# A change to a kernel

A Trainium2 kernel in Tile. Each change is traced through the code before it is run; then its result is given, and at the end why.

## The inputs

From the reference program:

~~~python
kernel_name = 'mk_macaron_d1_jaxref_r4_919c31'
_drawn_inputs = setup_inputs
def setup_inputs(seed: int=0):
    np.random.seed(seed)
    _w = jnp.asarray
    def _L0_attn_setup():
        import jax, jax.numpy as jnp
        import numpy as np
        THETA = 10000.0
        def _rope(x, cos, sin):
            xr = x.reshape(*x.shape[:-1], -1, 2)
            x0, x1 = (xr[..., 0], xr[..., 1])
            o0 = x0 * cos - x1 * sin
            o1 = x0 * sin + x1 * cos
            return jnp.stack([o0, o1], axis=-1).reshape(x.shape)
        key = jax.random.key(seed)
        ks = jax.random.split(key, 7)
        B, S, D = (4, 512, 256)
        sd = 1.0 / np.sqrt(D)
        return {'x': jax.random.normal(ks[0], (B, S, D), dtype=jnp.float32), 'wq_w': jax.random.normal(ks[1], (D, D), dtype=jnp.float32) * sd, 'wq_b': jax.random.normal(ks[2], (D,), dtype=jnp.float32) * 0.01, 'wk_w': jax.random.normal(ks[3], (D, D), dtype=jnp.float32) * sd, 'wk_b': jax.random.normal(ks[4], (D,), dtype=jnp.float32) * 0.01, 'wv_w': jax.random.normal(ks[5], (D, D), dtype=jnp.float32) * sd, 'wv_b': jax.random.normal(ks[6], (D,), dtype=jnp.float32) * 0.01}
    _L0_attn_in = _L0_attn_setup()
    def _L0_ffn_setup():
        import jax, jax.numpy as jnp
        import numpy as np
        DIM = 256
        HIDDEN = 768
        SCALE = 1.0 / 127.0
        def _dequant(w_int, dtype):
            return w_int.astype(dtype) * jnp.asarray(SCALE, dtype)
        key = jax.random.key(seed)
        k_x, k_g, k_u, k_d = jax.random.split(key, 4)
        x = jax.random.normal(k_x, (4, 512, DIM), dtype=jnp.float32)
        w_gate = jax.random.randint(k_g, (HIDDEN, DIM), -127, 128, dtype=jnp.int32)
        w_up = jax.random.randint(k_u, (HIDDEN, DIM), -127, 128, dtype=jnp.int32)
        w_down = jax.random.randint(k_d, (DIM, HIDDEN), -127, 128, dtype=jnp.int32)
        return {'x': x, 'w_gate': w_gate, 'w_up': w_up, 'w_down': w_down}
    _L0_ffn_in = _L0_ffn_setup()
    _d = {'L0_attn_x': _L0_attn_in['x'], 'L0_attn_wq_w': _L0_attn_in['wq_w'], 'L0_attn_wq_b': _L0_attn_in['wq_b'], 'L0_attn_wk_w': _L0_attn_in['wk_w'], 'L0_attn_wk_b': _L0_attn_in['wk_b'], 'L0_attn_wv_w': _L0_attn_in['wv_w'], 'L0_attn_wv_b': _L0_attn_in['wv_b'], 'L0_ffn_w_gate': _L0_ffn_in['w_gate'], 'L0_ffn_w_up': _L0_ffn_in['w_up'], 'L0_ffn_w_down': _L0_ffn_in['w_down']}
    _x0 = _d['L0_attn_x']
    _d['L0_attn_x'] = jax.random.normal(jax.random.fold_in(jax.random.key(seed), 1), (16, 512, 256), dtype=_x0.dtype)
    del _x0
    return _d
def setup_inputs(seed=0):
    import zlib
    import numpy as np
    out = dict(_drawn_inputs(seed))
    spreads = {}
    factors = {'L0_attn_wq_w': 22.76,
     'L0_attn_wq_b': 200.0,
     'L0_attn_wk_w': 22.744,
     'L0_attn_wk_b': 200.0,
     'L0_attn_wv_w': 22.726,
     'L0_attn_wv_b': 200.0}
    for name, (base, spread) in spreads.items():
        noise = np.random.default_rng([zlib.crc32(name.encode()), seed]).standard_normal(out[name].shape)
        drawn = base * np.exp(spread * noise) if base else spread * noise
        out[name] = jnp.asarray(drawn.astype(out[name].dtype))
    for name, factor in factors.items():
        out[name] = (out[name] * factor).astype(out[name].dtype)
    return out
~~~

## The kernel

This version passes the check below.

~~~python
from contextlib import ExitStack
import numpy as np
import concourse.bass as bass
import concourse.tile as tile
from concourse import mybir
from concourse.masks import make_identity
from concourse._compat import with_exitstack
F32 = mybir.dt.float32
F32R = mybir.dt.float32r
I32 = mybir.dt.int32
AF = mybir.ActivationFunctionType
ALU = mybir.AluOpType
AX = mybir.AxisListType
P = 128
Q = 32
NQ = P // Q
B, S, D = 16, 512, 256
HID = 768
NC = S // P
KD = D // P
NH = HID // P
EPS = 1e-5
WSCALE = 1.0 / 127.0
DOWN = 0.5 * WSCALE * WSCALE
QSCALE = 1.0 / 16.0
THETA = 10000.0
EXACT = 4096.0
LAG = 2
@with_exitstack
def macaron_kernel(ctx: ExitStack, tc: tile.TileContext, x, wq, wk, wv, bq, bk, bv, wg, wu, wd, cos, sin, out):
    nc = tc.nc
    const = ctx.enter_context(tc.tile_pool(name="const", bufs=1))
    stat = ctx.enter_context(tc.tile_pool(name="stat", bufs=3))
    scratch = ctx.enter_context(tc.tile_pool(name="scratch", bufs=2, space=bass.MemoryType.DRAM))
    ps_mm = ctx.enter_context(tc.tile_pool(name="ps_mm", bufs=4, space=bass.MemoryType.PSUM))
    ps_tr = ctx.enter_context(tc.tile_pool(name="ps_tr", bufs=2, space=bass.MemoryType.PSUM))
    ps_acc = ctx.enter_context(tc.tile_pool(name="ps_acc", bufs=2, space=bass.MemoryType.PSUM))
    xs = [const.tile([P, NC, D], F32, name=f"x{b}") for b in range(B)]
    wr = {
        "g": const.tile([P, KD, HID], F32R, name="wg_r"),
        "u": const.tile([P, KD, HID], F32R, name="wu_r"),
        "d": const.tile([P, NH, D], F32R, name="wd_r"),
    }
    wq_sb = const.tile([P, KD, 2, P], F32, name="wq_sb")
    wk_sb = const.tile([P, KD, 2, P], F32, name="wk_sb")
    wv_sb = const.tile([P, KD, D], F32, name="wv_sb")
    bq_sb = const.tile([P, 2], F32, name="bq_sb")
    bk_sb = const.tile([P, 2], F32, name="bk_sb")
    bv_sb = const.tile([P, D], F32, name="bv_sb")
    cos_sb = const.tile([P, S], F32, name="cos_sb")
    sin_sb = const.tile([P, S], F32, name="sin_sb")
    weights = {
        "g": wg.rearrange("(k p) h -> p k h", p=P),
        "u": wu.rearrange("(k p) h -> p k h", p=P),
        "d": wd.rearrange("(k p) d -> p k d", p=P),
    }
    def load_x(b):
        nc.sync.dma_start(out=xs[b], in_=x[b].rearrange("(p c) d -> p c d", c=NC))
    order = ExitStack()
    order.enter_context(tc.manual_schedule())
    stage = ExitStack()
    staged = stage.enter_context(tc.tile_pool(name="staged", bufs=1))
    wi = {w: staged.tile(list(wr[w].shape), I32, name=f"w{w}_i") for w in "gud"}
    load_x(0)
    for w in "gud":
        nc.sync.dma_start(out=wi[w], in_=weights[w])
    for b in range(1, 4):
        load_x(b)
    eps = const.tile([P, 1], F32, name="eps")
    nc.gpsimd.memset(eps, EPS)
    one = const.tile([P, 1], F32, name="one")
    nc.gpsimd.memset(one, 1.0)
    root = stat.tile([P, 1], F32, name="root", bufs=1)
    nc.scalar.activation(root, eps, AF.Sqrt)
    ident = const.tile([P, P], F32, name="ident")
    make_identity(nc, ident)
    stages = [(phase, b) for phase in range(3) for b in range(B)]
    class Norm:
        def __init__(self, i, pool):
            self.x = xs[stages[i][1]]
            self.mv = stat.tile([P, NC, 2], F32, name="mv")
            self.rstd = stat.tile([P, NC], F32, name="rstd")
            self.shift = stat.tile([P, NC], F32, name="shift")
            self.pool, self.z = pool, None
        def measure(self, tiles):
            found = []
            for c in tiles:
                found.append(stat.tile([P, 6], F32, name="st", bufs=4))
                nc.vector.bn_stats(found[-1], self.x[:, c, :])
            for c, st in zip(tiles, found):
                nc.vector.bn_aggr(self.mv[:, c, :], st)
        def root(self):
            nc.scalar.activation(self.rstd, self.mv[:, :, 1], AF.Sqrt, bias=eps, scale=1.0)
            nc.vector.reciprocal(self.rstd, self.rstd)
        def newton(self):
            rstd = self.rstd
            var = stat.tile([P, NC], F32, name="var")
            nc.gpsimd.tensor_scalar(var, self.mv[:, :, 1], EPS, None, ALU.add)
            nc.gpsimd.tensor_scalar(rstd.bitcast(I32), var.bitcast(I32), -0.5, float(0x5F3759DF), ALU.mult, ALU.add)
            for _ in range(3):
                t = stat.tile([P, NC], F32, name="newton")
                nc.gpsimd.tensor_tensor(t, rstd, rstd, ALU.mult)
                nc.gpsimd.tensor_tensor(t, t, var, ALU.mult)
                nc.gpsimd.tensor_scalar(t, t, -0.5, 1.5, ALU.mult, ALU.add)
                nc.gpsimd.tensor_tensor(rstd, rstd, t, ALU.mult)
        def shifts(self):
            nc.gpsimd.tensor_scalar(self.shift, self.mv[:, :, 0], -1.0, None, ALU.mult)
            nc.gpsimd.tensor_tensor(self.shift, self.shift, self.rstd, ALU.mult)
        def norm(self, tiles):
            if self.z is None:
                self.z = self.pool.tile([P, NC, D], F32, name="z", bufs=1)
            for c in tiles:
                nc.scalar.activation(
                    self.z[:, c, :],
                    self.x[:, c, :],
                    AF.Identity,
                    bias=self.shift[:, c : c + 1],
                    scale=self.rstd[:, c : c + 1],
                )
    def by_tile(t):
        return t.rearrange("p (a c j) -> p c a j", c=NC, j=Q)
    def tiled(t):
        return t.rearrange("p (c a j) -> p c a j", a=NQ, j=Q)
    TURNED = [P, NQ, KD, NC * Q]
    def turned_on_tensor(z, k):
        tr = ps_tr.tile([P, S], F32, name="tr")
        for c in range(NC):
            nc.tensor.transpose(tr[:, bass.ts(c, P)], z[:, c, bass.ts(k, P)], ident)
        return tr
    def chunk(t, k):
        return t[:, :, k, :].rearrange("p a (c j) -> p c a j", j=Q)
    first = Norm(0, staged)
    first.measure(range(NC))
    first.root()
    first.shifts()
    first.norm(range(NC))
    high0 = const.tile(TURNED, F32R, name="high0")
    low0 = const.tile(TURNED, F32R, name="low0")
    large = stat.tile([P, 3], F32, name="large", bufs=1)
    for n, w in enumerate("gud"):
        nc.vector.tensor_reduce(
            large[:, n : n + 1], wi[w], AX.XY, ALU.max, apply_absolute_value=True
        )
    turns = [turned_on_tensor(first.z, k) for k in range(KD)]
    nc.scalar.copy(wr["g"], wi["g"])
    for k, tr in enumerate(turns):
        nc.scalar.copy(chunk(high0, k), tiled(tr))
    nc.scalar.copy(wr["u"], wi["u"])
    over = stat.tile([P, 3], F32, name="over", bufs=1)
    nc.vector.tensor_scalar(over, large, EXACT, None, ALU.is_gt)
    count = ps_acc.tile([1, 3], F32, name="acc")
    nc.tensor.matmul(count, one, over, start=True, stop=True)
    def low(k):
        nc.vector.tensor_tensor(chunk(low0, k), tiled(turns[k]), chunk(high0.bitcast(F32), k), ALU.subtract)
    low(0)
    found = stat.tile([1, 1], F32, name="found", bufs=1)
    nc.vector.tensor_reduce(found, count, AX.X, ALU.add)
    flag = stat.tile([1, 1], I32, name="flag", bufs=1)
    nc.vector.tensor_copy(flag, found)
    low(1)
    nc.scalar.copy(wr["d"], wi["d"])
    order.close()
    general = nc.values_load(flag, min_val=0, max_val=3 * P)
    stage.close()
    def layers(exact, work, att):
        constants = [
            (wq_sb, wq.rearrange("(k p) t e -> p k t e", p=P)),
            (wk_sb, wk.rearrange("(k p) t e -> p k t e", p=P)),
            (wv_sb, wv.rearrange("(k p) e -> p k e", p=P)),
            (bq_sb, bq.rearrange("(i t) -> i t", t=2)),
            (bk_sb, bk.rearrange("(i t) -> i t", t=2)),
            (bv_sb, bv.rearrange("(o d) -> o d", o=1).to_broadcast([P, D])),
            (cos_sb, cos),
            (sin_sb, sin),
        ]
        def load(i):
            if i + 4 < B:
                load_x(i + 4)
            if i < len(constants):
                nc.sync.dma_start(out=constants[i][0], in_=constants[i][1])
            if i == len(constants):
                nc.gpsimd.tensor_scalar(wq_sb, wq_sb, QSCALE, None, ALU.mult)
                nc.gpsimd.tensor_scalar(bq_sb, bq_sb, QSCALE, None, ALU.mult)
        if exact:
            wf = wr
        else:
            wf = {}
            for w in "gud":
                whole = att.tile(list(wr[w].shape), I32, name=f"w{w}_w", bufs=1)
                nc.sync.dma_start(out=whole, in_=weights[w])
                wf[w] = whole.bitcast(F32)
                nc.vector.tensor_copy(wf[w], whole)
        def planes(source, pool, shape, name, bufs, engine, seen=lambda t: t):
            if not exact:
                whole = pool.tile(shape, F32, name=f"{name}_w", tag=f"{name}_h", bufs=bufs)
                nc.scalar.copy(seen(whole), source)
                return [whole], lambda: None
            high = pool.tile(shape, F32R, name=f"{name}_h", tag=f"{name}_h", bufs=bufs)
            nc.scalar.copy(seen(high), source)
            low = pool.tile(shape, F32R, name=f"{name}_l", tag=f"{name}_l", bufs=bufs)
            return [high, low], lambda: engine.tensor_tensor(
                seen(low), source, seen(high.bitcast(F32)), ALU.subtract
            )
        norms, ready = {}, {}
        def measure(i, tiles):
            if i < len(stages):
                if i not in norms:
                    norms[i] = Norm(i, work)
                norms[i].measure(tiles)
        def newton(i):
            if i < len(stages):
                norms[i].newton()
                norms[i].shifts()
        def norm(i, tiles):
            if i < len(stages):
                norms[i].norm(tiles)
        def moved(name, blocks, shape, bufs):
            spread = scratch.tile([P, NQ, shape[1] * shape[2] * shape[3] // NQ], F32, name=f"{name}_d")
            nc.sync.dma_start(out=spread, in_=blocks)
            into = work.tile(shape, F32, name=name, bufs=bufs)
            for q in range(NQ):
                nc.sync.dma_start(
                    out=into[q * Q : (q + 1) * Q].rearrange("p a k f -> p a (k f)"),
                    in_=spread[:, q, :].rearrange("(a i) f -> i a f", i=Q),
                )
            return into
        def turn(i):
            if i >= len(stages):
                return
            z = norms.pop(i).z.rearrange("p c (k q i) -> p c k q i", q=NQ, i=Q)
            blocks = work.tile([P, NQ, KD, NC, Q], F32, name="blocks", bufs=1)
            for k in range(KD):
                nc.vector.transpose(
                    blocks[:, :, k, :, :].rearrange("p q c j -> p c q j"), z[:, :, k, :, :]
                )
            ready[i] = moved("zT", blocks.rearrange("p q k c j -> p q (k c j)"), TURNED, 2)
        def split(i):
            if i < len(stages) and stages[i][0] != 1:
                ready[i], rest = planes(ready[i], work, TURNED, "zT", 2, nc.gpsimd)
                rest()
        def product(ps, weight, tiles, start, stop):
            for n, t in enumerate(tiles):
                nc.tensor.matmul(
                    ps, weight, t, start=start and n == 0, stop=stop and n == len(tiles) - 1
                )
        def finish(i, half, acc, last):
            _, b = stages[i]
            x_half = xs[b][:, 2 * half : 2 * half + 2, :]
            nc.vector.scalar_tensor_tensor(x_half, acc, DOWN, x_half, ALU.mult, ALU.add)
            if last:
                nc.sync.dma_start(
                    out=out[b].rearrange("(p c) d -> p c d", c=NC)[:, 2 * half : 2 * half + 2, :], in_=x_half
                )
        behind = []
        def down_step(n):
            while len(behind) > n:
                behind.pop(0)()
        def ffn(i, last, beside):
            zT = ready.pop(i)
            accs = []
            def down(h, tiles):
                if not accs:
                    accs.extend(ps_acc.tile([P, 2, D], F32, name="acc") for _ in range(NC // 2))
                halves = [range(NC)] if h < NH - 1 else [(0, 1), (2, 3)]
                for half, tiles_of in enumerate(halves):
                    for n, t in enumerate(tiles):
                        for c in tiles_of:
                            nc.tensor.matmul(
                                accs[c // 2][:, c % 2, :],
                                t[:, bass.ts(c, P)],
                                wf["d"][:, h, :],
                                start=h == 0 and n == 0 and c % 2 == 0,
                                stop=h == NH - 1 and n == len(tiles) - 1,
                                skip_group_check=True,
                            )
                    if h == NH - 1:
                        finish(i, half, accs[half], last)
            for h in range(NH):
                gate = ps_mm.tile([P, S], F32, name="mm")
                up = ps_mm.tile([P, S], F32, name="mm")
                for ps, w in ((gate, "g"), (up, "u")):
                    for k in range(KD):
                        product(ps, wf[w][:, k, bass.ts(h, P)], [t[:, :, k, :] for t in zT], k == 0, k == KD - 1)
                act = work.tile([P, S], F32, name="act", bufs=2)
                nc.scalar.activation(act, gate, AF.Silu, scale=WSCALE)
                hid = ps_tr.tile([P, S], F32, name="tr")
                nc.vector.tensor_tensor(hid, act, up, ALU.mult)
                down_step(LAG - 1)
                beside(h)
                tiles, rest = planes(by_tile(hid), work, [P, S], "hT", 5, nc.vector, tiled)
                rest()
                behind.append(lambda h=h, tiles=tiles: down(h, tiles))
                beside(h + 0.5)
        def steady(i, within=None):
            first = i == 2 * B
            split_at = {1: 4, 2 * B: 4, 2 * B + 1: 3}.get(i, 1)
            def beside(h):
                if h == 0:
                    if first:
                        measure(i + 2, range(NC))
                        newton(i + 2)
                    else:
                        measure(i + 3, (0, 1))
                    load(i)
                if h == 1 and first:
                    measure(i + 3, (0, 1))
                if h == split_at:
                    split(i + 1)
                if h == 2:
                    measure(i + 3, (2, 3))
                    newton(i + 3)
                    if i == 1:
                        norm(i + 2, range(NC))
                if h == 3 and first:
                    norm(i + 2, range(NC))
                if h == (4 if first else 3):
                    turn(i + 2)
                if h == 3.5 and within:
                    within()
                if h == 4 and not first:
                    norm(i + 3, (0, 1))
                if h == 5:
                    norm(i + 3, range(NC) if first else (2, 3))
            return beside
        def opening(h):
            if h == 0:
                load(0)
            elif h == 1:
                measure(2, range(NC))
                newton(2)
                norm(1, range(NC))
            elif h == 3:
                measure(3, range(NC))
                newton(3)
            elif h in (2.5, 3.5):
                k = int(h) - 2
                tr = turned_on_tensor(norms[1].z, k)
                if k == 0 and exact:
                    ready[1] = [work.tile(TURNED, F32R, name=f"zT_{n}", tag=f"zT_{n}") for n in "hl"]
                elif k == 0:
                    ready[1] = [work.tile(TURNED, F32, name="zT_w", tag="zT_h")]
                nc.scalar.copy(chunk(ready[1][0], k), tiled(tr))
                if exact:
                    high, low = ready[1]
                    nc.vector.tensor_tensor(chunk(low, k), tiled(tr), chunk(high.bitcast(F32), k), ALU.subtract)
            elif h == 4:
                norm(2, range(NC))
            elif h == 5:
                turn(2)
        def queries_keys(i):
            zT = ready[i]
            rotated = []
            for w, bias, name, tag in ((wq_sb, bq_sb, "q", "zT_h"), (wk_sb, bk_sb, "k", "zT_l")):
                pair = []
                for t in range(2):
                    ps = ps_mm.tile([P, S], F32, name="mm")
                    for k in range(KD):
                        nc.tensor.matmul(
                            ps, w[:, k, t, :], zT[:, :, k, :], start=(k == 0), stop=(k == KD - 1)
                        )
                    ts = []
                    for table, tname in ((cos_sb, "c"), (sin_sb, "s")):
                        r = work.tile([P, S], F32, name=f"r{t}{tname}", tag="rope", bufs=6 if exact else 4)
                        nc.vector.scalar_tensor_tensor(
                            r, ps, bias[:, t : t + 1], table, ALU.add, ALU.mult
                        )
                        ts.append(r)
                    pair.append(ts)
                (ec, es), (oc, os_) = pair
                rot = work.tile([P, 2, S], F32, name=f"{name}rot", tag=tag)
                nc.gpsimd.tensor_tensor(rot[:, 0, :], ec, os_, ALU.subtract)
                nc.gpsimd.tensor_tensor(rot[:, 1, :], es, oc, ALU.add)
                rotated.append(rot)
            return rotated
        def bank(a, name):
            pool, tag = (ps_acc, "acc") if a < 2 else (ps_tr, "tr")
            return pool.tile([P, D + 1], F32, name=name, tag=tag)
        def values(i, beside=lambda a: None):
            zT = ready.pop(i)
            v = att.tile([P, NC, D + 1], F32, name="v", tag="v", bufs=3)
            nc.gpsimd.memset(v[:, :, D : D + 1], 1.0)
            for a in range(NQ):
                ps = bank(a, "v_ps")[:, :D]
                for k in range(KD):
                    nc.tensor.matmul(ps, zT[:, a, k, :], wv_sb[:, k, :], start=(k == 0), stop=(k == KD - 1))
                nc.vector.tensor_tensor(v[:, a, :D], ps, bv_sb, ALU.add)
                beside(a)
            return v
        def probabilities(q, k):
            blocks = att.tile([P, NQ, NC, NQ, Q], F32, name="eblocks", bufs=1)
            waiting = []
            def turn_one():
                a, e = waiting.pop(0)
                nc.vector.transpose(
                    blocks[:, :, :, a, :].rearrange("p q t j -> p t q j"),
                    e.rearrange("p (t q i) -> p t q i", q=NQ, i=Q),
                )
            for a in range(NQ):
                ps = ps_mm.tile([P, S], F32, name="mm")
                for t in range(2):
                    nc.tensor.matmul(
                        ps, q[:, t, bass.ts(a, P)], k[:, t, :], start=(t == 0), stop=(t == 1)
                    )
                top = stat.tile([P, 1], F32, name="top", bufs=4)
                nc.vector.tensor_reduce(top, ps, AX.X, ALU.max, negate=True)
                e = work.tile([P, S], F32, name="e", tag="hT_h", bufs=5)
                nc.scalar.activation(e, ps, AF.Exp, bias=top, scale=1.0)
                if waiting:
                    turn_one()
                waiting.append((a, e))
            turn_one()
            return moved("eT", blocks.rearrange("p q t a j -> p q (t a j)"), [P, NC, NC, P], 2 if exact else 1)
        def weighted(b, eT, v, bank=bank):
            for c in range(NC):
                ps = bank(c, "o_ps")
                for j in range(NC):
                    nc.tensor.matmul(ps, eT[:, c, j, :], v[:, j, :], start=(j == 0), stop=(j == NC - 1))
                inv = stat.tile([P, 1], F32, name="inv", bufs=4)
                nc.vector.reciprocal(inv, ps[:, D : D + 1])
                nc.vector.scalar_tensor_tensor(
                    xs[b][:, c, :], ps[:, :D], inv, xs[b][:, c, :], ALU.mult, ALU.add
                )
        if exact:
            ready[0] = [high0, low0]
        else:
            whole = work.tile(TURNED, F32, name="whole", tag="zT_h")
            nc.vector.tensor_tensor(whole, high0.bitcast(F32), low0.bitcast(F32), ALU.add)
            ready[0] = [whole]
        measure(1, range(NC))
        newton(1)
        rotated = []
        for i in range(B):
            within = (lambda: rotated.extend(queries_keys(B))) if i == B - 1 else None
            ffn(i, False, opening if i == 0 else steady(i, within))
        down_step(0)
        turn(B + 2)
        before = None
        for b in range(B):
            i = B + b
            eT = probabilities(*rotated)
            if b == 0:
                v = values(i)
            else:
                norm(i + 2, range(NC))
            split(i + 1)
            here = (b, eT, v)
            if b + 1 < B:
                rotated = queries_keys(i + 1)
                def beside(a):
                    if a == 0:
                        measure(i + 3, (0, 1))
                    elif a == 2:
                        measure(i + 3, (2, 3))
                v = values(i + 1, beside)
            if b > 0:
                turn(i + 2)
            if b + 1 < B:
                newton(i + 3)
            if before:
                weighted(*before)
            before = here
        for i in range(2 * B, 3 * B):
            within = lambda: weighted(*before, bank=lambda c, name: bank(2, name))
            ffn(i, True, steady(i, within if i == 2 * B else None))
        down_step(0)
    with tc.If(general == 0) as arms:
        with tc.tile_pool(name="work", bufs=2) as work, tc.tile_pool(name="att", bufs=2) as att:
            with tc.manual_schedule():
                layers(True, work, att)
    with arms.Else():
        with tc.tile_pool(name="work", bufs=2) as work, tc.tile_pool(name="att", bufs=2) as att:
            with tc.manual_schedule():
                layers(False, work, att)
def _rope_tables():
    freq = np.float32(1.0) / np.float32(THETA) ** (np.arange(0, D, 2, dtype=np.float32) / np.float32(D))
    angle = freq[:, None] * np.arange(S, dtype=np.float32)[None, :]
    columns = np.arange(S).reshape(NQ, Q, NC).transpose(0, 2, 1).ravel()
    return [np.ascontiguousarray(f(angle)[:, columns], dtype=np.float32) for f in (np.cos, np.sin)]
def kernel(**inputs):
    import concourse.bacc as bacc
    from concourse.bass_utils import run_bass_kernel_spmd
    given = {k: np.asarray(v) for k, v in inputs.items()}
    def even_odd(w):
        return w.T.reshape(D, D // 2, 2).transpose(0, 2, 1)
    cos, sin = _rope_tables()
    laid = {
        "x": given["L0_attn_x"],
        "wq": even_odd(given["L0_attn_wq_w"]),
        "wk": even_odd(given["L0_attn_wk_w"]),
        "wv": given["L0_attn_wv_w"].T,
        "bq": given["L0_attn_wq_b"],
        "bk": given["L0_attn_wk_b"],
        "bv": given["L0_attn_wv_b"],
        "wg": given["L0_ffn_w_gate"].T,
        "wu": given["L0_ffn_w_up"].T,
        "wd": given["L0_ffn_w_down"].T,
        "cos": cos,
        "sin": sin,
    }
    nc = bacc.Bacc("TRN2", target_bir_lowering=False, num_devices=1)
    arrays, args = {}, []
    for name, a in laid.items():
        a = np.ascontiguousarray(a)
        arrays[f"in_{name}_dram"] = a
        args.append(
            nc.dram_tensor(f"in_{name}_dram", a.shape, mybir.dt.from_np(a.dtype), kind="ExternalInput").ap()
        )
    args.append(nc.dram_tensor("out_dram", (B, S, D), F32, kind="ExternalOutput").ap())
    with tile.TileContext(nc) as tc:
        macaron_kernel(tc, *args)
    r = run_bass_kernel_spmd(nc, [arrays], core_ids=[0])
    return r.results[0]["out_dram"]
~~~

## The check

Each version is built for the chip and then run in the instruction-level simulator with its race detector on. The run must end, and the outputs must be finite and agree with the reference within bounds. A version can fail by a data race, a semaphore race, a deadlock, NaN or inf, wrong values, a read of memory that it has not written, or a refusal by the build. The simulator fills memory that was never written with NaN and refuses most reads of bytes that still belong to an earlier tile. Tile gives a tile its slot at its first write; tiles of one tag take their slots in the order in which the code first writes them, while other ready work may be reordered; a deadlock over slots is found when the kernel is built.

## Change 1, to the kernel above

~~~diff
--- before.py
+++ after.py
@@ -62,8 +62,9 @@
     staged = stage.enter_context(tc.tile_pool(name="staged", bufs=1))
     wi = {w: staged.tile(list(wr[w].shape), I32, name=f"w{w}_i") for w in "gud"}
     load_x(0)
-    for w in "gud":
-        nc.sync.dma_start(out=wi[w], in_=weights[w])
+    parts = [("g", slice(0, KD)), ("u", slice(0, KD)), ("d", slice(0, NH // 2)), ("d", slice(NH // 2, NH))]
+    for w, part in parts:
+        nc.sync.dma_start(out=wi[w][:, part, :], in_=weights[w][:, part, :])
     for b in range(1, 4):
         load_x(b)
     eps = const.tile([P, 1], F32, name="eps")
@@ -72,15 +73,22 @@
     nc.gpsimd.memset(one, 1.0)
     root = stat.tile([P, 1], F32, name="root", bufs=1)
     nc.scalar.activation(root, eps, AF.Sqrt)
+    still = staged.tile([P, S], F32, name="still")
+    nc.gpsimd.memset(still, 0.0)
     ident = const.tile([P, P], F32, name="ident")
     make_identity(nc, ident)
+    def idle(columns):
+        ps = ps_mm.tile([P, S], F32, name="mm")
+        nc.tensor.matmul(ps[:, :columns], ident, still[:, :columns], start=True, stop=True)
+    for _ in range(5):
+        idle(S)
     stages = [(phase, b) for phase in range(3) for b in range(B)]
     class Norm:
-        def __init__(self, i, pool):
+        def __init__(self, i, pool, own=""):
             self.x = xs[stages[i][1]]
-            self.mv = stat.tile([P, NC, 2], F32, name="mv")
-            self.rstd = stat.tile([P, NC], F32, name="rstd")
-            self.shift = stat.tile([P, NC], F32, name="shift")
+            self.mv = stat.tile([P, NC, 2], F32, name=f"mv{own}", bufs=1 if own else 3)
+            self.rstd = stat.tile([P, NC], F32, name=f"rstd{own}", bufs=1 if own else 3)
+            self.shift = stat.tile([P, NC], F32, name=f"shift{own}", bufs=1 if own else 3)
             self.pool, self.z = pool, None
         def measure(self, tiles):
             found = []
@@ -122,10 +130,12 @@
     def tiled(t):
         return t.rearrange("p (c a j) -> p c a j", a=NQ, j=Q)
     TURNED = [P, NQ, KD, NC * Q]
-    def turned_on_tensor(z, k):
+    def turned_on_tensor(z, k, fill=0):
         tr = ps_tr.tile([P, S], F32, name="tr")
         for c in range(NC):
             nc.tensor.transpose(tr[:, bass.ts(c, P)], z[:, c, bass.ts(k, P)], ident)
+            if fill:
+                idle(fill)
         return tr
     def chunk(t, k):
         return t[:, :, k, :].rearrange("p a (c j) -> p c a j", j=Q)
@@ -136,31 +146,33 @@
     first.norm(range(NC))
     high0 = const.tile(TURNED, F32R, name="high0")
     low0 = const.tile(TURNED, F32R, name="low0")
-    large = stat.tile([P, 3], F32, name="large", bufs=1)
-    for n, w in enumerate("gud"):
+    large = stat.tile([P, len(parts)], F32, name="large", bufs=1)
+    for n, (w, part) in enumerate(parts):
         nc.vector.tensor_reduce(
-            large[:, n : n + 1], wi[w], AX.XY, ALU.max, apply_absolute_value=True
+            large[:, n : n + 1], wi[w][:, part, :], AX.XY, ALU.max, apply_absolute_value=True
         )
-    turns = [turned_on_tensor(first.z, k) for k in range(KD)]
-    nc.scalar.copy(wr["g"], wi["g"])
+    turns = [turned_on_tensor(first.z, k, P if k == 0 else 0) for k in range(KD)]
+    idle(S)
+    idle(S)
+    nc.gpsimd.tensor_copy(wr["g"], wi["g"])
+    nc.scalar.activation(root, eps, AF.Silu)
     for k, tr in enumerate(turns):
         nc.scalar.copy(chunk(high0, k), tiled(tr))
     nc.scalar.copy(wr["u"], wi["u"])
-    over = stat.tile([P, 3], F32, name="over", bufs=1)
+    over = stat.tile([P, len(parts)], F32, name="over", bufs=1)
     nc.vector.tensor_scalar(over, large, EXACT, None, ALU.is_gt)
-    count = ps_acc.tile([1, 3], F32, name="acc")
+    count = ps_acc.tile([1, len(parts)], F32, name="acc")
     nc.tensor.matmul(count, one, over, start=True, stop=True)
-    def low(k):
-        nc.vector.tensor_tensor(chunk(low0, k), tiled(turns[k]), chunk(high0.bitcast(F32), k), ALU.subtract)
-    low(0)
-    found = stat.tile([1, 1], F32, name="found", bufs=1)
-    nc.vector.tensor_reduce(found, count, AX.X, ALU.add)
     flag = stat.tile([1, 1], I32, name="flag", bufs=1)
-    nc.vector.tensor_copy(flag, found)
-    low(1)
+    with nc.allow_low_precision(reason="a count of at most 4 * P"):
+        nc.vector.tensor_reduce(flag, count, AX.X, ALU.add)
+    for k, tr in enumerate(turns):
+        nc.vector.tensor_tensor(chunk(low0, k), tiled(tr), chunk(high0.bitcast(F32), k), ALU.subtract)
     nc.scalar.copy(wr["d"], wi["d"])
+    second = Norm(1, None, "1")
+    second.measure(range(NC))
     order.close()
-    general = nc.values_load(flag, min_val=0, max_val=3 * P)
+    general = nc.values_load(flag, min_val=0, max_val=len(parts) * P)
     stage.close()
     def layers(exact, work, att):
         constants = [
@@ -201,7 +213,7 @@
             return [high, low], lambda: engine.tensor_tensor(
                 seen(low), source, seen(high.bitcast(F32)), ALU.subtract
             )
-        norms, ready = {}, {}
+        norms, ready = {1: second}, {}
         def measure(i, tiles):
             if i < len(stages):
                 if i not in norms:
@@ -332,8 +344,10 @@
             elif h == 3:
                 measure(3, range(NC))
                 newton(3)
-            elif h in (2.5, 3.5):
-                k = int(h) - 2
+            elif h == 5:
+                turn(2)
+            if h in (3.5, 4):
+                k = int(2 * h) - 7
                 tr = turned_on_tensor(norms[1].z, k)
                 if k == 0 and exact:
                     ready[1] = [work.tile(TURNED, F32R, name=f"zT_{n}", tag=f"zT_{n}") for n in "hl"]
@@ -343,10 +357,8 @@
                 if exact:
                     high, low = ready[1]
                     nc.vector.tensor_tensor(chunk(low, k), tiled(tr), chunk(high.bitcast(F32), k), ALU.subtract)
-            elif h == 4:
+            if h == 4:
                 norm(2, range(NC))
-            elif h == 5:
-                turn(2)
         def queries_keys(i):
             zT = ready[i]
             rotated = []
@@ -426,7 +438,7 @@
             whole = work.tile(TURNED, F32, name="whole", tag="zT_h")
             nc.vector.tensor_tensor(whole, high0.bitcast(F32), low0.bitcast(F32), ALU.add)
             ready[0] = [whole]
-        measure(1, range(NC))
+        second.pool = work
         newton(1)
         rotated = []
         for i in range(B):
~~~

### Trace

1. The hunks in order.
 - Hunk 1: the "d" load is cut into two DMAs over `wi["d"]` rows 0..3 and 3..6.
 - Hunk 2: adds `still` (2 KiB per partition in `staged`), `idle` (matmuls into tag "mm" of `ps_mm`, never read), and an `own` suffix for `mv`, `rstd`, `shift` with `bufs=1`.
 - Hunk 3: `turned_on_tensor` gains `fill`.
 - Hunk 4: `large`, `over` and `count` grow to 4 columns. `wr["g"]` is copied by gpsimd, a Silu is added on `root`, `flag` is reduced directly to I32, and `low0` is written after the flag. `second = Norm(1, None, "1")` is made and measured before the branch.
 - Hunk 5: `norms` starts as `{1: second}`.
 - Hunks 6 and 7: the transposes of stage 1 move to h = 3.5 and 4.
 - Hunk 8: `measure(1)` becomes `second.pool = work`.

2. Loads. `parts` is g 0:2, u 0:2, d 0:3, d 3:6 (NH = 6). All of `wi` is covered, with matching shapes on both sides, `[128,3,256]` for each "d" part. The four reductions read exactly those parts into columns 0..3, so `large` is fully written before `over` reads it.

3. Idle matmuls. Are their operands written? `make_identity(nc, ident)` and `nc.gpsimd.memset(still, 0.0)` stand above the loop. The output is `[128,512]` F32 = 2048 bytes, one bank. There are 5 + 4 + 2 = 11 calls over 4 "mm" slots. Each tile has one writer and no reader, so its slot frees on that write, and TensorE writes in program order. With `start=True` each write overwrites, and the Trainium skill's PSUM page limits the clearing of bits to the bank written. The "tr" accumulators are in other banks. Nothing is disturbed.

4. The count. `count` is `[1,4]`, from `one` `[128,1]` and `over` `[128,4]`, in the "acc" tag as before. `flag` takes an fp32 sum of at most 512 as I32, exact, under `allow_low_precision`; the values are below 2^24. The bound `len(parts) * P` = 512 fits. Drawn weights lie within ±127, so `general` is 0 and the first arm is the one executed.

5. The gpsimd copy. Both operands are in SBUF, so the ban on GpSimd in PSUM does not apply. It writes F32R, the dtype that `wr["g"]` is declared with. The Silu rewrites `root`, which nothing reads. The subtractions for `low0` read `turns` and `high0`, both written above by TensorE and `nc.scalar.copy`. `turns` holds both "tr" slots until then, and no other "tr" tile is asked for before. Closed.

6. Stats of stage 1. `mv1` is written by `second.measure` from `xs[1]`, loaded by `load_x(1)`. The "st" tag has 4 slots: the four of `first` are consumed by its `bn_aggr`, then four more for `second`. `rstd1` and `shift1` get their first write inside an arm, and in both arms. `xs[4]` is likewise a tile of an outer pool first written by `load_x` within an arm. Their pool `stat` remains open throughout, so the slots live.

7. Opening order in the first arm. At h = 1, `norm(1, ...)` finds `z` None and makes it from the first `work`, tag "z", `bufs=1`. At h = 3.5, `k = 7 - 7 = 0`; at h = 4, `k = 8 - 7 = 1`. Both k are turned, and `ready[1]` exists after the first. At h = 4 the "tr" slots hold hid(4) and the new `tr`; the `tr` of k = 0 was drained by the copy and subtraction at 3.5. `norm(2, ...)` stands after the transposes at h = 4, so the z of stage 2 takes the single slot after the last read of z1 in this arm. At h = 5 `turn(2)` reads it. `ready[1]` is complete before `split(2)` or `ffn(1)`. Sound for one arm taken alone.

8. What of the second trace of `layers`? It is called twice in Python: `layers(True, ...)` then `layers(False, ...)`. Before the change `norms` began empty and each call made `Norm(1, work)` with `z` None. Now both calls take the same object: `norms, ready = {1: second}, {}`. The second call runs `second.pool = work`, which resets the pool but not `z`. Stage 1 is never popped (`norms.pop(i)` is in `turn`, and opening reads `norms[1].z` directly), and a pop from the dictionary would not clear the attribute anyway.

9. So in the Else arm `norm(1, range(NC))` tests `if self.z is None`, finds the tile of the first arm, allocates nothing, and emits four ScalarE writes to it; `turned_on_tensor(norms[1].z, k)` then emits eight transposes reading it. That tile belongs to a `work` pool whose `with` has been left.

10. Consequence for slots. A tile's release depends on all its accessors. The accessors of z1 now include instructions of the Else arm. In the first arm, `norm(2, ...)` needs the one "z" slot, so it must follow z1's release; that release must follow the Else arm's writes and transposes; the Else arm stands after the whole first arm. Stage 2's z waits for instructions that stand behind it. The cycle does not depend on data: it is in the traced program although the Else arm would not execute. Could the closing of the pool end the tile early instead? Then the Else arm uses a released tile, which a builder might refuse; the printed lines do not show that check.

11. Remaining places. The added stat tiles are 32 + 16 + 16 bytes per partition; `staged` grows by 2 KiB and closes before the arms. Neither needs a sum. The missing `measure(1)` is supplied by `second.measure`, ahead of `newton(1)` in each arm.

12. Weighing. Everything in the executed arm holds. The fault is the stale `second.z` across the two traces. It is certain on every schedule and met at build. By the release rule it shows as a slot for "z" that is never freed, a deadlock found when the kernel is built; an outright refusal of the released tile is the next likeliest form.

Verdict before the run: it deadlocks (chance of passing: 8 in 100).

### Result

The version deadlocked.

~~~text
DeadlockException: Deadlock detected!
  line 521, in kernel: with tile.TileContext(nc) as tc:
~~~

## Trying a fix

Steps 8 to 10 found it: `DeadlockException` at the exit of `tile.TileContext(nc)` fits `second.z` surviving from the first arm into the Else arm. Each trace of `layers` must begin with no `z`, so the reset belongs beside `second.pool = work`; `mv1` must stay shared.

~~~diff
--- before.py
+++ after.py
@@ -439,5 +439,5 @@
             nc.vector.tensor_tensor(whole, high0.bitcast(F32), low0.bitcast(F32), ALU.add)
             ready[0] = [whole]
-        second.pool = work
+        second.pool, second.z = work, None
         newton(1)
         rotated = []
~~~

With `z` reset, `norm(1, ...)` makes a tile from the current arm's `work` in each trace, so the release of each z1 rests only on its own arm and `norm(2, ...)` can follow it. No tile or byte is added beyond the earlier version. The remaining risk is a fault hidden by the deadlock: `rstd1` and `shift1` are first written in an arm, and the idle matmuls and direct I32 reduction have not run. The walk found those sound. Chance of passing: 88 in 100.

The patched version passed the check.

The run confirms that clearing `z` at the start of each trace is enough for the check; it was not made on a chip. It does not show the exact slot cycle, nor any hunk by itself. The patch cures the fault: each arm makes its own tile of stage 1. The try's sentence that no tile is added needs a correction: the Else arm now makes a `z` of stage 1 that the failed version did not make there. That tile takes the one "z" slot that stage 2 needs anyway, so no byte is added. In the Else arm stage 2's `z` must then wait for stage 1's, as it did before the change. The patch gives up no part of the change; the shared statistics stay. The printed code keeps other handles into the closed pool `staged` (`first.z`, `wi`, `still`), but none of those tiles is used after `stage.close()`.

## Why change 1 failed

The deciding rule is that a tile's slot is released only after all accessors of the tile, those traced in a later arm included. It comes from how Tile generates releases; that the handle is shared is read in the code. That the builder reached the deadlock by this very cycle stays likely, since the message names no tile. Before the change, `norms` began empty, so each call of `layers` made its own `Norm(1, work)` with no `z`.

On a chip. The build stops while the instructions are being ordered, so no program exists and nothing reaches a chip.

The trace in hindsight. Steps 8 to 10 decided it, and they hold. Step 10 left open whether the builder would refuse a released tile; the result shows a deadlock at the build. The pass of the patched version, which differs in one line, also supports the closures of steps 2 to 7 and 11 in the simulator, for the version as a whole and not hunk by hunk. The Else arm was built there, but by step 4 the drawn weights select the first arm, so its values were not tested.

To carry over. When an object that caches a tile is moved out of a function traced once per branch arm, check that every cached handle to a tile of an arm's own pool, not just the pool, is reset or replaced before the trace of the next arm uses it; otherwise instructions of the second arm become accessors of the first arm's tile.
